# A change to a kernel

A Trainium2 kernel in Tile for eight cores. Each change is traced through the code before it is run; then its result is given, and at the end why.

## The inputs

From the reference program:

~~~python
kernel_name = 'mk_flamingo_gated_d1_seqx_r4_ed6da2'
~~~

The reference program's inputs, by name, type and shape, before any split over the cores:

~~~text
x: bfloat16 [8, 512, 512]
ctx_2048: bfloat16 [8, 1601, 512]
g_xattn: bfloat16 [1]
g_ffn: bfloat16 [1]
L0_xattn_wq: bfloat16 [512, 512]
L0_xattn_bq: bfloat16 [512]
L0_xattn_wkv: bfloat16 [1024, 512]
L0_xattn_bkv: bfloat16 [1024]
L0_xattn_wp: bfloat16 [512, 512]
L0_xattn_bp: bfloat16 [512]
L0_ffn_gate_w: bfloat16 [32, 512]
L0_ffn_gate_bias: bfloat16 [32]
L0_ffn_w1: bfloat16 [32, 512, 256]
L0_ffn_w2: bfloat16 [32, 256, 512]
L0_ffn_w3: bfloat16 [32, 512, 256]
L0_ffn_shared_gate: bfloat16 [512, 512]
L0_ffn_shared_up: bfloat16 [512, 512]
L0_ffn_shared_down: bfloat16 [512, 512]
~~~

## The kernel

This version passes the check below. Parts that the changes do not touch are left out, as marked.

~~~python
import numpy as np
import concourse.bass as bass
import concourse.tile as tile
from concourse import mybir
from concourse.replica_groups import get_cc_xor_peer_info
BF = mybir.dt.bfloat16
F16 = mybir.dt.float16
F32 = mybir.dt.float32
I32 = mybir.dt.int32
U32 = mybir.dt.uint32
ALU = mybir.AluOpType
ACTF = mybir.ActivationFunctionType
AX = mybir.AxisListType
PSUM = bass.MemoryType.PSUM
GROUPS = [list(range(8))]
MAGIC = 12582912.0
M = 1601
MT = 13
LAST = M - 12 * 128
NP = 6
LAG = 3
BG = 4
PWQ, PWP = 2, 21
AT = {1: (5, 6, 7, 7, 8, 8, 9, 10, 11, 12), 2: (13, 14, 15, 16, 17, 18, 19, 20, 21, 22), 3: (20, 21, 22, 23, 24, 25, 26, 27, 28, 29), 4: 31}
ORDER = ((1, 0), (1, 1), (1, 2), (1, 3), (2, 0), (3, 0), (2, 1), (3, 1), (2, 2), (3, 2), (2, 3), (3, 3))
SHIFT = 10.0
ALLAX = ("core_a", "core_b", "hbm")
def input_shard_spec():
    return {
        "x": (ALLAX, None, None),
        "ctx_2048": (ALLAX, None, None),
        "L0_ffn_w1": (ALLAX, None, None),
        "L0_ffn_w2": (ALLAX, None, None),
        "L0_ffn_w3": (ALLAX, None, None),
    }
def mrows(i):
    return 128 if i < 12 else LAST
def kernel(tc, ins, outs):
    nc = tc.nc
    V, A, G, T, SY = nc.vector, nc.scalar, nc.gpsimd, nc.tensor, nc.sync
# ... lines 41 to 43 left out
    cst_cm = tc.tile_pool(name="cst", bufs=1)
    cst = cst_cm.__enter__()
    wk_cm = tc.tile_pool(name="wk", bufs=2)
    wk = wk_cm.__enter__()
    sm_cm = tc.tile_pool(name="sm", bufs=4)
    sm = sm_cm.__enter__()
    att_cm = tc.tile_pool(name="att", bufs=1)
    att = att_cm.__enter__()
    ap_cm = tc.tile_pool(name="ap", bufs=2, reuse_waits="tile")
    ap = ap_cm.__enter__()
    hd_cm = tc.tile_pool(name="hd", bufs=1)
    hd = hd_cm.__enter__()
    cin = ins["ctx_2048"][0, :, :]
    xs = cst.tile([128, 4, 512], BF, name="xs")
    xin = ins["x"].rearrange("b (t p) c -> p (b t) c", p=128)
    wq = hd.tile([128, 4, 512], BF, name="wq")
    wqin = ins["L0_xattn_wq"].rearrange("(t p) c -> p t c", p=128)
    wqT = att.tile([128, 4, 512], BF, name="wqT", tag="wqT")
    wq0 = att.tile([128, 4, 256], BF, name="wq0")
    wk0 = att.tile([128, 4, 256], BF, name="wk0")
    wkvT = att.tile([128, 4, 1024], BF, name="wkvT", tag="wkvT")
    ctxT = att.tile([128, 4, MT * 128], BF, name="ctxT", tag="ctxT")
    wkvin = ins["L0_xattn_wkv"]
    ctx = hd.tile([128, 4, 512], BF, name="ctx")
    wkv = hd.tile([128, 512], BF, name="wkv")
    SY.dma_start(out=xs[:, 0, :], in_=xin[:, 0, :])
    A.dma_start(out=wq[:, 0, :], in_=wqin[:, 0, :])
# ... lines 71 to 77 left out
    bqc = cst.tile([128, 4], BF, name="bqc")
    gg = cst.tile([128, 2], BF, name="gg")
    with nc.allow_non_contiguous_dma(reason="bias columns"):
        A.dma_start(out=bqc[:], in_=ins["L0_xattn_bq"][:].rearrange("(t p) -> p t", p=128))
    with nc.allow_non_contiguous_dma(reason="last row"):
        SY.dma_start(out=ctxT[:, :, 1600:1601], in_=cin[1600:1601, :].rearrange("o (k p) -> p k o", p=128))
    bvb = cst.tile([128, 512], BF, name="bvb")
# ... lines 85 to 87 left out
    bpb = cst.tile([128, 512], BF, name="bpb")
    gbb = cst.tile([128, 32], BF, name="gbb")
    SY.dma_start(out=gbb[:], in_=ins["L0_ffn_gate_bias"][:].unsqueeze(0).to_broadcast([128, 32]))
    wp = hd.tile([128, 4, 512], BF, name="wp")
    gw = cst.tile([32, 512], BF, name="gw")
    SY.dma_start(out=gw[:], in_=ins["L0_ffn_gate_w"][:, :])
    nshift = cst.tile([128, 1], F32, name="nshift")
    V.memset(nshift[:], -SHIFT)
    warm = cst.tile([128, 1], F32, name="warm")
    A.activation(warm[:], nshift[:], ACTF.Exp)
    magic = cst.tile([128, 1], F32, name="magic")
    V.memset(magic[:], MAGIC)
    Di = cst.tile([128, 128], I32, name="Di")
    G.iota(Di[:], pattern=[[1, 128]], base=0, channel_multiplier=-1)
    mhalf = cst.tile([128, 1], F32, name="mhalf")
    G.memset(mhalf[:], -0.5)
    D = cst.tile([128, 128], BF, name="D")
    V.tensor_copy(D[:], Di[:])
    ident = cst.tile([128, 128], BF, name="ident")
    V.tensor_single_scalar(ident[:], D[:], 0.0, op=ALU.is_equal)
    ident32 = cst.tile([128, 128], F32, name="ident32")
    V.tensor_copy(ident32[:], ident[:])
    ones32 = cst.tile([128, 128], F32, name="ones32")
    G.memset(ones32[:], 1.0)
    tri = cst.tile([128, 128], BF, name="tri")
    ones = cst.tile([128, 128], BF, name="ones")
    it32i = cst.tile([128, 32], I32, name="it32i")
    G.iota(it32i[:], pattern=[[1, 32]], base=0, channel_multiplier=0)
    it32 = cst.tile([128, 32], F32, name="it32")
    pid = G.partition_id()
    spid = SY.partition_id()
    rowi = cst.tile([128, 1], I32, name="rowi")
    G.iota(rowi[:], pattern=[[0, 1]], base=0, channel_multiplier=1)
    rowf = cst.tile([128, 1], F32, name="rowf")
    zt = cst.tile([128, 128], BF, name="zt")
    dup = cst.tile([128, 2, 2, 2, 32], F32, name="dup")
    for pp_ in range(2):
        V.tensor_copy(dup[:, pp_], ident32[:, 64 * pp_:64 * pp_ + 64].rearrange("x (a d) -> x a d", d=32).unsqueeze(2).to_broadcast([128, 2, 2, 32]))
    lowi = cst.tile([128, 1], I32, name="lowi")
    V.tensor_single_scalar(lowi[:], rowi[:], 32, op=ALU.bitwise_and)
    nlow = cst.tile([128, 1], F32, name="nlow")
    V.tensor_copy(nlow[:], lowi[:])
    V.tensor_single_scalar(nlow[:], nlow[:], -1.0 / 32.0, op=ALU.mult)
    sb2 = cst.tile([128, 8, 2], F32, name="sb2")
    ggf = cst.tile([128, 2], F32, name="ggf")
    tg = cst.tile([128, 2], F32, name="tg")
    tgfh = cst.tile([128, 1], F32, name="tgfh")
    hall = nc.dram_tensor("hall", [4, 8, 128, 512], BF)
    yall = nc.dram_tensor("yall", [4096 + 128, 512], BF)
    tabi = cst.tile([128, 8, 8], I32, name="tabi")
    G.iota(tabi[:], pattern=[[1, 8], [-1, 8]], base=0, channel_multiplier=0)
    tab = cst.tile([128, 8, 8], F32, name="tab")
    m8 = cst.tile([128, 8], F32, name="m8")
    rbi = cst.tile([128, 8, 4], I32, name="rbi")
    G.iota(rbi[:], pattern=[[128, 8], [1024, 4]], base=0, channel_multiplier=0)
    rbt = cst.tile([128, 32], F32, name="rbt")
    ohA = cst.tile([128, 4, 4, 32], F32, name="ohA")
    lpA = cst.tile([128, 4, 4], F32, name="lpA")
    wA = cst.tile([128, 4, 4], F32, name="wA")
    rbA = cst.tile([128, 4, 4], F32, name="rbA")
    flag = cst.tile([128, 1], I32, name="flag")
    nbad = cst.tile([128, 1], F32, name="nbad")
    rzA = cst.tile([128, 4, 4, 4], F32, name="rzA")
    srcf = cst.tile([128, 4], F32, name="srcf")
    it128 = cst.tile([128, 128], BF, name="it128")
    idacc = cst.tile([128, 64], BF, name="idacc")
    sgw = cst.tile([128, 32], F32, name="sgw")
    amq = cst.tile([128, 4, 4], F32, name="amq")
    pidf = cst.tile([128, 1], F32, name="pidf")
    def tg_prep():
# ... lines 158 to 164 left out
        V.tensor_reduce(out=pidf[:], in_=m8[:], axis=AX.X, op=ALU.add)
# ... lines 166 to 171 left out
        G.tensor_copy(ggf[:], gg[:])
        A.activation(tg[:], ggf[:], ACTF.Tanh)
        G.tensor_single_scalar(tgfh[:], tg[:, 1:2], 0.5, op=ALU.mult)
    def run(*gens):
        gens = list(gens)
        while gens:
            for gn in list(gens):
                try:
                    next(gn)
                except StopIteration:
                    gens.remove(gn)
    def g_stats(src, tagp, res):
        st = sm.tile([128, 6], F32, name="st", tag="st" + tagp)
        V.bn_stats(st[:], src)
        yield
        mv = sm.tile([128, 2], F32, name="mv", tag="mv" + tagp)
        V.bn_aggr(mv[:], st[:])
        yield
        ve = sm.tile([128, 1], F32, name="ve", tag="ve" + tagp)
        V.tensor_single_scalar(ve[:], mv[:, 1:2], 1e-5, op=ALU.add)
        rstd = sm.tile([128, 1], F32, name="rstd", tag="rs" + tagp)
        G.tensor_tensor(out=rstd[:], in0=ve[:], in1=mhalf[:], op=ALU.pow)
        yield
        res["ln"] = (mv, rstd)
    def layer_stats(src, tagp):
        r = {}
        run(g_stats(src, tagp, r))
        return r["ln"]
    def round_clamp(src, inv, dst, eng):
        r1 = wk.tile([128, 512], F32, name="r1", tag="r1")
        if eng is A:
            A.activation(r1[:], src, ACTF.Identity, scale=inv, bias=magic[:])
        else:
            eng.tensor_scalar(out=r1[:], in0=src, scalar1=inv, scalar2=MAGIC, op0=ALU.mult, op1=ALU.add)
        for _ in range(1 if eng is V else 3):
            yield
        V.tensor_scalar(out=dst, in0=r1[:], scalar1=-MAGIC, scalar2=127.0, op0=ALU.add, op1=ALU.min)
        yield
    def diag_of(s):
        sdg = sm.tile([128, 128], F32, name="sdiag", tag="sdiag", bufs=4)
        V.tensor_single_scalar(sdg[:], ident32[:], s, op=ALU.mult)
        return sdg
    def g_quant(src, tagp, res):
        am = sm.tile([128, 1], F32, name="am", tag="am" + tagp)
        V.tensor_reduce(out=am[:], in_=src, axis=AX.X, op=ALU.max, apply_absolute_value=True)
# ... lines 217 to 220 left out
        inv = sm.tile([128, 1], F32, name="inv", tag="inv" + tagp)
# ... lines 222 to 224 left out
        s = sm.tile([128, 1], F32, name="s", tag="s" + tagp)
# ... lines 226 to 228 left out
    def quant_scale(src, tagp):
        r = {}
        run(g_quant(src, tagp, r))
        return r["q"]
    def weight_scale(wt, o0, o1, s, inv, tagp):
        n = o1 - o0
        am = sm.tile([128, n], F32, name="am", tag="wam" + tagp, bufs=1)
# ... lines 236 to 238 left out
        sh = sm.tile([128, n], BF, name="wsh", tag="wsh" + tagp, bufs=1)
        lo = sm.tile([128, n], F32, name="wlo", tag="wlo" + tagp, bufs=1)
        r = sm.tile([128, n], F32, name="wr", tag="wr" + tagp, bufs=1)
# ... lines 242 to 259 left out
        f = sm.tile([128, n], F32, name="wf", tag="wf" + tagp, bufs=1)
        V.scalar_tensor_tensor(out=f[:], in0=am[:], scalar=-(2.0 ** -25), in1=r[:], op0=ALU.mult, op1=ALU.is_gt)
# ... lines 262 to 264 left out
        V.scalar_tensor_tensor(out=f[:], in0=f[:], scalar=-2.0, in1=r[:], op0=ALU.mult, op1=ALU.add)
        yield
        V.tensor_scalar(out=f[:], in0=f[:], scalar1=2.0 ** -21, scalar2=1.0, op0=ALU.mult, op1=ALU.add)
# ... lines 268 to 270 left out
        V.scalar_tensor_tensor(out=inv, in0=inv, scalar=127.0, in1=f[:], op0=ALU.mult, op1=ALU.mult)
        yield
    q2 = att.tile([128, 8, 512], F16, name="q2", tag="q2")
    KT2 = att.tile([128, 8, MT * 128], F16, name="KT2", tag="KT2")
    Va = att.tile([128, MT, 16, 33], F16, name="Va", tag="Va")
    xqT = att.tile([128, 4, 512], BF, name="xqT", tag="xqT")
    sxb = att.tile([128, 512], F32, name="sxb")
    wpT = cst.tile([128, 4, 512], BF, name="wpT")
    swp = cst.tile([128, 512], F32, name="swp")
    gwT = cst.tile([128, 4, 32], F32, name="gwT")
    swq = cst.tile([128, 4, 2], F32, name="swq")
    V.tensor_copy(swq[:, :, 1], bqc[:])
    invq = cst.tile([128, 4], F32, name="invq")
    swpc = cst.tile([128, 4], F32, name="swpc")
    invp = cst.tile([128, 4], F32, name="invp")
    osb = [None] * 4
    base = cst.tile([128, 4, 512], F32, name="base")
    selb = cst.tile([128, 4, 32], BF, name="selb")
    ps_cm = tc.tile_pool(name="ps", bufs=2, space=PSUM)
    ps = ps_cm.__enter__()
    pS_cm = tc.tile_pool(name="pS", bufs=2, space=PSUM)
    pS = pS_cm.__enter__()
    pA_cm = tc.tile_pool(name="pA", bufs=2, space=PSUM)
    pA = pA_cm.__enter__()
    def transpose4(src_fn, dst, rows=128, eng=None, clamp=False):
        pt = ps.tile([128, 4, 128], src_fn(0).dtype, name="pt", tag="m")
        for k in range(4):
            T.transpose(pt[:, k, :rows], src_fn(k), ident[:rows, :rows])
        if clamp:
            V.tensor_single_scalar(dst, pt[:, :, :rows], -127.0, op=ALU.max)
        elif eng is A:
            A.copy(dst, pt[:, :, :rows])
        else:
            V.tensor_copy(dst, pt[:, :, :rows])
    def bcast_row(sdg, dst, scalar=None):
        psx = ps.tile([128, 128], F32, name="psx", tag="m")
        T.matmul(psx[:], ones32[:], sdg[:], start=True, stop=True)
        if scalar is None:
            V.tensor_copy(dst, psx[:])
        else:
            V.tensor_single_scalar(dst, psx[:], scalar, op=ALU.mult)
    pre = {}
    def wq_pre(o0, o1, eng):
        yield from weight_scale(wq, o0, o1, swq[:, o0:o1, 0], invq[:, o0:o1], "q%d" % o0)
        for o in range(o0, o1):
            wqd = wk.tile([128, 512], BF, name="wqd", tag="wqd%d" % o, bufs=1)
            yield from round_clamp(wq[:, o, :], invq[:, o:o + 1], wqd[:], eng)
            pre["wq", o] = wqd
            yield
    def wq_prep(o):
# ... lines 321 to 323 left out
        pt = ps.tile([128, 4, 128], BF, name="pt", tag="m")
# ... lines 325 to 330 left out
        pd = ps.tile([128, 2, 2], F32, name="pd", tag="m")
# ... lines 332 to 334 left out
    def wp_pre():
        yield from weight_scale(wp, 0, 4, swpc[:], invp[:], "p")
        for o in range(4):
            wpd = wk.tile([128, 512], BF, name="wpd", tag="wpd%d" % o, bufs=1)
            yield from round_clamp(wp[:, o, :], invp[:, o:o + 1], wpd[:], G)
            pre["wp", o] = (wpd, diag_of(swpc[:, o:o + 1]))
            yield
    def wp_prep(o):
        bg_done("pwp")
        wpd, sdg = pre["wp", o]
        transpose4(lambda k: wpd[:, k * 128:(k + 1) * 128], wpT[:, :, o * 128:(o + 1) * 128], clamp=True)
        bcast_row(sdg, swp[:, o * 128:(o + 1) * 128], tg[:, 0:1])
    def x_pre(t, eng):
        r = {}
        yield from g_stats(xs[:, t, :], "x", r)
        mv, rstd = r["ln"]
        xn = wk.tile([128, 512], F32, name="xn", tag="xn")
        V.tensor_scalar(out=xn[:], in0=xs[:, t, :], scalar1=mv[:, 0:1], scalar2=rstd[:], op0=ALU.subtract, op1=ALU.mult)
        yield
        yield from g_quant(xn[:], "x", r)
        s, inv = r["q"]
        xq = wk.tile([128, 512], BF, name="xq", tag="xq", bufs=4)
        yield from round_clamp(xn[:], inv[:], xq[:], eng)
        pre["x", t] = (diag_of(s[:]), xq)
    def x_prep(t):
        if t:
            bg_done("px%d" % t)
        sdg, xq = pre["x", t]
        transpose4(lambda k: xq[:, k * 128:(k + 1) * 128], xqT[:, :, t * 128:(t + 1) * 128], clamp=True)
        bcast_row(sdg, sxb[:, t * 128:(t + 1) * 128])
    def dup_cols(dst, src):
        dv = dst.rearrange("p k (h r d) -> p k h r d", r=2, d=32)
        for r in range(2):
            V.tensor_copy(dv[:, :, :, r, :], src.rearrange("p k (h d) -> p k h d", d=32))
    def q_dup(pr, t0, t1):
        n = (t1 - t0) * 128
        pq = ps.tile([128, 512], F32, name="pq", tag="m")
        for k in range(4):
            T.matmul(pq[:, :n], wq0[:, k, pr * 128:(pr + 1) * 128], xqT[:, k, t0 * 128:t1 * 128], start=(k == 0), stop=(k == 3))
        qf = wk.tile([128, 512], F32, name="qf", tag="qf", bufs=1)
        V.scalar_tensor_tensor(out=qf[:, :n], in0=pq[:, :n], scalar=sb2[:, pr, 0:1], in1=sxb[:, t0 * 128:t1 * 128], op0=ALU.mult, op1=ALU.mult)
        qh = wk.tile([128, 512], F16, name="qh", tag="qh")
        V.tensor_single_scalar(qh[:, :n], qf[:, :n], sb2[:, pr, 1:2], op=ALU.add)
        V.scalar_tensor_tensor(out=qf[:, :n], in0=qh[:, :n], scalar=nlow[:], in1=qf[:, :n], op0=ALU.mult, op1=ALU.add)
        V.tensor_single_scalar(q2[:, pr, t0 * 128:t1 * 128], qf[:, :n], sb2[:, pr, 1:2], op=ALU.add)
    def q_proj(g, t0, t1):
        n = (t1 - t0) * 128
        pq = ps.tile([128, 512], F32, name="pq", tag="m")
# ... lines 383 to 386 left out
        qf = wk.tile([128, 512], F32, name="qf", tag="qf", bufs=1)
        V.scalar_tensor_tensor(out=qf[:, :n], in0=pq[:, :n], scalar=swq[:, g, 0:1], in1=sxb[:, t0 * 128:t1 * 128], op0=ALU.mult, op1=ALU.mult)
        qh = wk.tile([128, 2, 512], F16, name="qh", tag="qh2")
        V.tensor_single_scalar(qh[:, 0, :n], qf[:, :n], swq[:, g, 1:2], op=ALU.add)
        V.scalar_tensor_tensor(out=qh[:, 1, :n], in0=qf[:, :n], scalar=swq[:, g, 1:2], in1=qh[:, 0, :n], op0=ALU.add, op1=ALU.subtract)
        for h in range(4):
            for r in range(2):
                p0 = 64 * (h % 2) + 32 * r
                G.dma_start(out=q2[p0:p0 + 32, 2 * g + h // 2, t0 * 128:t1 * 128], in_=qh[32 * h:32 * h + 32, r, :n])
    def k_dup(pr, c, eng=None):
        n = 512 if c < 3 else LAST
        pk = ps.tile([128, 512], F32, name="pk", tag="m")
        for k in range(4):
            if k == 2 and n > 128:
                yield True
            T.matmul(pk[:, :n], wk0[:, k, pr * 128:(pr + 1) * 128], ctxT[:, k, c * 512:c * 512 + n], start=(k == 0), stop=(k == 3))
        (A.copy if eng is A else V.tensor_copy)(KT2[:, pr, c * 512:c * 512 + n], pk[:, :n])
    ktg = {}
    def k_proj(g, c):
        n = 512 if c < 3 else LAST
        if c == 0:
            ktg[g] = att.tile([128, MT * 128], F16, name="KTg", tag="KTg", bufs=1)
        pk = ps.tile([128, 512], F32, name="pk", tag="m")
# ... lines 410 to 419 left out
    def v_proj(g, c):
        mts = list(range(c * 4, min(c * 4 + 4, MT)))
        r = 128 if c < 3 else LAST
        pv = ps.tile([128, 4, 128], F32, name="pv", tag="m")
        for j, i in enumerate(mts):
            if j == 2:
                yield True
            for k in range(4):
                T.matmul(pv[:r, j, :], ctxT[:, k, i * 128:i * 128 + r], wkvT[:, k, 512 + g * 128:512 + (g + 1) * 128], start=(k == 0), stop=(k == 3))
        n = len(mts)
        (A.copy if g == 0 else V.tensor_copy)(Va[:r, c * 4:c * 4 + n, g * 4:g * 4 + 4, 0:32], pv[:r, 0:n, :].rearrange("p j (h d) -> p j h d", d=32))
    SCALE = 1.0 / float(np.sqrt(32.0))
    side = []
    done = set()
    def add(tag, fn, *args, at=0):
        side.append((tag, fn, args, at))
    half = []
    def pop():
        if half:
            run(half.pop())
        elif side:
            gn = side[0][1](*side[0][2])
            if gn is not None and next(gn, None):
                half.append(gn)
                return
        else:
            return
        done.add(side.pop(0)[0])
    def need(*tags):
        for tag in tags:
            while tag not in done:
                assert side, tag
                pop()
    def base_prep():
        tbp = wk.tile([128, 512], F32, name="tbp", tag="xn")
        V.tensor_single_scalar(tbp[:], bpb[:], tg[:, 0:1], op=ALU.mult)
        yield
        for t in range(4):
            V.tensor_tensor(out=base[:, t, :], in0=xs[:, t, :], in1=tbp[:], op=ALU.add)
            for _ in range(4):
                yield
    mw = {}
    def gw_prep():
        transpose4(lambda k: gw[:, k * 128:(k + 1) * 128], gwT[:], rows=32)
        pw = ps.tile([128, 32], F32, name="pw", tag="m")
        for k in range(4):
            T.matmul(pw[:], ones32[:], gwT[:, k, :], start=(k == 0), stop=(k == 3))
        V.tensor_copy(sgw[:], pw[:])
    def expert_tiles():
        mw["w"] = (att.tile([128, 4, 4, 256], BF, name="w1", tag="wkvT"), mw["pool"].tile([128, 4, 2, 512], BF, name="w2", tag="w2"),
                   att.tile([128, 4, 4, 256], BF, name="w3", tag="ctxT"))
        w1, w2, w3 = mw["w"]
        for e in range(4):
            SY.dma_start(out=w1[:, e], in_=ins["L0_ffn_w1"][e].rearrange("(k p) f -> p k f", p=128))
            SY.dma_start(out=w3[:, e], in_=ins["L0_ffn_w3"][e].rearrange("(k p) f -> p k f", p=128))
            SY.dma_start(out=w2[:, e], in_=ins["L0_ffn_w2"][e].rearrange("(k p) f -> p k f", p=128))
    def expert_weights():
        bg_done("base")
        hd_cm.__exit__(None, None, None)
        mw["cm"] = tc.tile_pool(name="mw", bufs=1)
        mw["pool"] = mw["cm"].__enter__()
        expert_tiles()
        sh["sd"] = mw["pool"].tile([128, 4, 512], BF, name="sd")
        SY.dma_start(out=sh["sd"][:], in_=ins["L0_ffn_shared_down"].rearrange("(t p) c -> p t c", p=128))
    def ffn_weights():
        sh["sg"] = att.tile([128, 4, 512], BF, name="sg", tag="xqT")
        sh["su"] = att.tile([128, 4, 512], BF, name="su", tag="wqT")
        for n in ("sg", "su"):
            SY.dma_start(out=sh[n][:], in_=ins["L0_ffn_shared_" + {"sg": "gate", "su": "up"}[n]].rearrange("(t p) c -> p t c", p=128))
    sh = {}
    def run_(fn, *a):
        run(fn(*a))
    pt = ps.tile([128, 4, 128], BF, name="pt", tag="m")
# ... lines 493 to 495 left out
    for r in range(2):
        A.copy(wd[:, :, :, r, :], pt[:].rearrange("p k (h d) -> p k h d", d=32))
    for i in range(4):
        transpose4(lambda k: ctx[:, i, k * 128:(k + 1) * 128], ctxT[:, :, i * 128:(i + 1) * 128], eng=A)
# ... lines 500 to 508 left out
    def bg(tag, gn):
        bgs.append([tag, gn, 0])
# ... lines 511 to 527 left out
    def bg_done(tag):
        while tag not in done:
            assert bgs, tag
            bg_step(1)
    def chain(*items):
        for tag, gn in items:
            yield from gn
            done.add(tag)
# ... lines 536 to 568 left out
    def load_late(i):
        if i == 0:
            SY.dma_start(out=wq[:, 1:4, :], in_=wqin[:, 1:4, :])
        else:
            SY.dma_start(out=bpb[:], in_=ins["L0_xattn_bp"][:].unsqueeze(0).to_broadcast([128, 512]))
            SY.dma_start(out=wp[:], in_=ins["L0_xattn_wp"].rearrange("(t p) c -> p t c", p=128))
    def qtag(g, qt):
        if g == 0:
            return ("q00", "q01", "q02", "q02")[qt]
        return "q%d0" % g
# ... lines 579 to 583 left out
    live = {}
    def unit_S(u):
        g, qt, c, pair = u
        need(qtag(g, qt))
        need("kd%d" % g if g else "k0%d" % c)
        mts = list(range(c * 4, min(c * 4 + 4, MT)))
        r = 128 if c < 3 else LAST
        S = pS.tile([128, 2, 512], F32, name="S", tag="S")
        for j, (mi, p) in enumerate([(mi, pair) for mi in mts] if pair < 2 else [(mts[0], 0), (mts[0], 1)]):
            for a in range(2):
                T.matmul(S[:r, a, j * 128:(j + 1) * 128], KT2[64 * a:64 * a + 64, 2 * g + p, mi * 128:mi * 128 + r],
                         q2[64 * a:64 * a + 64, 2 * g + p, qt * 128:(qt + 1) * 128], start=True, stop=True, skip_group_check=True)
        live[u] = S
    def unit_exp(u):
        g, qt, c, pair = u
        n = 512 if c < 3 else 256
        r = 128 if c < 3 else LAST
        S = live[u]
        P = ap.tile([128, 2, 512], F16, name="P", tag="P", bufs=NP)
        A.activation(P[:r, :, :n], S[:r, :, :n], ACTF.Exp, scale=SCALE, bias=nshift[:r, :])
        live[u] = P
    def unit_AV(u):
# ... lines 606 to 609 left out
        if c == 0 and pair == 0:
            if g:
                avs[(g, qt)] = pA.tile([128, 4, 33], F32, name="av", tag="av")[:]
            elif qt % 2 == 0:
                t2 = pA.tile([128, 2, 4, 33], F32, name="av", tag="av")
                avs[(0, qt)], avs[(0, qt + 1)] = t2[:, 0], t2[:, 1]
        av = avs[(g, qt)]
        P = live.pop(u)
# ... lines 618 to 623 left out
        if c == 3:
            if osb[qt] is None:
                osb[qt] = ap.tile([128, 512], F32, name="osb", tag="osb%d" % qt, bufs=1)
# ... lines 627 to 633 left out
    def tail(t):
# ... lines 635 to 638 left out
        oq = ap.tile([128, 512], BF, name="oq", tag="oq", bufs=1)
# ... lines 640 to 643 left out
        z["oqT"] = ap.tile([128, 4, 128], BF, name="oqT", tag="oqT", bufs=1)
# ... lines 645 to 647 left out
        po = ps.tile([128, 512], F32, name="po", tag="m")
# ... lines 649 to 652 left out
        xt = wk.tile([128, 512], F32, name="xt", tag="xn")
        V.scalar_tensor_tensor(out=xt[:], in0=po[:], scalar=z["s"][:], in1=swp[:], op0=ALU.mult, op1=ALU.mult)
        yield
        x1 = base[:, t, :]
        V.tensor_tensor(out=x1, in0=xt[:], in1=x1, op=ALU.add)
        yield
        z["x1"] = x1
        yield 2
        ph = ps.tile([128, 4, 128], F32, name="ph", tag="m")
        for k in range(4):
            if k == 2 and t < 3:
                yield 1
            T.transpose(ph[:, k, :], x1[:, k * 128:(k + 1) * 128], ident32[:])
        hT32 = ap.tile([128, 4, 128], F32, name="hT32", tag="hT32", bufs=1)
        st = sm.tile([128, 6], F32, name="st", tag="sth")
        V.bn_stats(st[:], x1)
        yield
        V.tensor_copy(hT32[:], ph[:])
        yield
        mv = sm.tile([128, 2], F32, name="mv", tag="mvh")
        V.bn_aggr(mv[:], st[:])
        yield
        ve = sm.tile([128, 1], F32, name="ve", tag="veh")
        V.tensor_single_scalar(ve[:], mv[:, 1:2], 1e-5, op=ALU.add)
        rstd = sm.tile([128, 1], F32, name="rstd", tag="rsh")
        G.tensor_tensor(out=rstd[:], in0=ve[:], in1=mhalf[:], op=ALU.pow)
        nm = sm.tile([128, 1], F32, name="nmh", tag="nmh")
        V.tensor_single_scalar(nm[:], mv[:, 0:1], -1.0, op=ALU.mult)
        yield 2
        pg = ps.tile([128, 32], F32, name="pg", tag="m")
        for k in range(4):
            T.matmul(pg[:], hT32[:, k, :], gwT[:, k, :], start=(k == 0), stop=(k == 3))
        hr = sm.tile([128, 1], F32, name="hr", tag="hrh")
        V.tensor_single_scalar(hr[:], rstd[:], 0.5, op=ALU.mult)
        yield
        sc = sm.tile([128, 32], F32, name="sc", tag="sc")
        V.scalar_tensor_tensor(out=sc[:], in0=sgw[:], scalar=nm[:], in1=pg[:], op0=ALU.mult, op1=ALU.add)
        yield
        A.activation(sc[:], sc[:], ACTF.Tanh, scale=hr[:])
        hb = z.get("hb") or ap.tile([128, 512], BF, name="hb", tag="hb%d" % t, bufs=1)
        V.tensor_scalar(out=hb[:], in0=x1, scalar1=mv[:, 0:1], scalar2=rstd[:], op0=ALU.subtract, op1=ALU.mult)
        z["hb"] = hb
        yield "hb"
        z["sc"] = sc
        sc = z["sc"]
        V.tensor_scalar(out=sc[:], in0=sc[:], scalar1=0.5, scalar2=0.5, op0=ALU.mult, op1=ALU.add)
        yield
        scb = sm.tile([128, 32], F32, name="scb", tag="scb")
        V.tensor_tensor(out=scb[:], in0=sc[:], in1=gbb[:], op=ALU.add)
        yield
        srt = sm.tile([128, 4, 8], F32, name="srt", tag="srt")
        for gi in range(4):
            V.max(out=srt[:, gi, :], in_=scb[:, gi * 8:(gi + 1) * 8])
        gs = sm.tile([128, 8], F32, name="gs", tag="gs")
        V.memset(gs[:], -3.0e38)
        yield
        V.tensor_tensor(out=gs[:, 0:4], in0=srt[:, :, 0], in1=srt[:, :, 1], op=ALU.add)
        yield
        gsr = sm.tile([128, 8], F32, name="gsr", tag="gsr")
        V.max(out=gsr[:], in_=gs[:])
        yield
        gix = sm.tile([128, 8], U32, name="gix", tag="gix")
        V.max_index(out=gix[:], in_max=gsr[:], in_values=gs[:])
        yield
        gixf = sm.tile([128, 2], F32, name="gixf", tag="gixf")
        V.tensor_copy(gixf[:], gix[:, 0:2])
        yield
        gm = sm.tile([128, 2, 4], F32, name="gm", tag="gm")
        V.tensor_tensor(out=gm[:], in0=it32[:, 0:4].unsqueeze(1).to_broadcast([128, 2, 4]), in1=gixf[:].unsqueeze(2).to_broadcast([128, 2, 4]), op=ALU.is_equal)
        yield
        gmask = sm.tile([128, 4], F32, name="gmask", tag="gmask")
        V.tensor_tensor(out=gmask[:], in0=gm[:, 0, :], in1=gm[:, 1, :], op=ALU.add)
        yield
        tmp = sm.tile([128, 32], F32, name="tmp", tag="tmp")
        V.tensor_tensor(out=tmp[:].rearrange("p (g e) -> p g e", e=8), in0=scb[:].rearrange("p (g e) -> p g e", e=8), in1=gmask[:].unsqueeze(2).to_broadcast([128, 4, 8]), op=ALU.mult)
        yield
        tv = sm.tile([128, 8], F32, name="tv", tag="tv")
        V.max(out=tv[:], in_=tmp[:])
        yield
        tix = sm.tile([128, 8], U32, name="tix", tag="tix")
        V.max_index(out=tix[:], in_max=tv[:], in_values=tmp[:])
        yield
        tixf = sm.tile([128, 4], F32, name="tixf", tag="tixf")
# ... lines 736 to 738 left out
        V.tensor_tensor(out=oh, in0=it32[:].unsqueeze(1).to_broadcast([128, 4, 32]), in1=tixf[:].unsqueeze(2).to_broadcast([128, 4, 32]), op=ALU.is_equal)
        yield
        V.tensor_reduce(out=selb[:, t, :], in_=oh.rearrange("p k e -> p e k"), axis=AX.X, op=ALU.max)
        yield
        rk = sm.tile([128, 4, 32, 2], BF, name="rk", tag="rk", bufs=1)
# ... lines 744 to 749 left out
        pp = ps.tile([128, 32], F32, name="pp", tag="m")
        for u in range(t + 1):
            T.matmul(pp[:], tri[:] if u == t else ones[:], selb[:, u, :], start=(u == 0), stop=(u == t))
        pk = sm.tile([128, 4, 32], F32, name="pk2", tag="pk2", bufs=1)
        V.tensor_tensor(out=pk[:], in0=oh, in1=pp[:].unsqueeze(1).to_broadcast([128, 4, 32]), op=ALU.mult)
        yield
        lp = lpA[:, t]
        V.tensor_reduce(out=lp, in_=pk[:], axis=AX.X, op=ALU.add)
        yield
        OHp = ap.tile([128, 4, 128], BF, name="OHp", tag="h32", bufs=1)
        V.tensor_tensor(out=OHp[:], in0=it128[:].unsqueeze(1).to_broadcast([128, 4, 128]), in1=lp.unsqueeze(2).to_broadcast([128, 4, 128]), op=ALU.is_equal)
        yield
        yield 2
        pi = ps.tile([128, 64], F32, name="pi", tag="m")
# ... lines 764 to 768 left out
            V.tensor_tensor(out=idacc[:], in0=pi[:], in1=idacc[:], op=ALU.add)
        yield 1
        hT = z.get("hT") or ap.tile([128, 4, 128], BF, name="hT", tag="hT%d" % t, bufs=1)
        transpose4(lambda k: z["hb"][:, k * 128:(k + 1) * 128], hT[:])
        z["hT"] = hT
        yield
        ww = sm.tile([128, 4, 32], F32, name="ww", tag="ww", bufs=1)
        V.tensor_tensor(out=ww[:], in0=oh, in1=sc[:].unsqueeze(1).to_broadcast([128, 4, 32]), op=ALU.mult)
        yield
        wts = wA[:, t]
        V.tensor_reduce(out=wts, in_=ww[:], axis=AX.X, op=ALU.add)
        yield
        wsum = sm.tile([128, 1], F32, name="wsum", tag="wsum")
        V.tensor_reduce(out=wsum[:], in_=wts, axis=AX.X, op=ALU.add)
        yield
        V.tensor_single_scalar(wsum[:], wsum[:], 1e-20, op=ALU.add)
        yield
        V.reciprocal(wsum[:], wsum[:])
        yield
        V.scalar_tensor_tensor(out=wsum[:], in0=wsum[:], scalar=2.0, in1=tg[:, 1:2], op0=ALU.mult, op1=ALU.mult)
        yield
        V.tensor_single_scalar(wts, wts, wsum[:], op=ALU.mult)
        yield
        rbk = sm.tile([128, 4, 32], F32, name="rbk", tag="ww", bufs=1)
        V.tensor_tensor(out=rbk[:], in0=oh, in1=rbt[:].unsqueeze(1).to_broadcast([128, 4, 32]), op=ALU.mult)
        yield
        V.tensor_reduce(out=rbA[:, t], in_=rbk[:], axis=AX.X, op=ALU.add)
        yield
    def safe_attention():
        idh = ap.tile([128, 128], F16, name="idh", tag="P", bufs=NP)
        V.tensor_copy(idh[:], ident[:])
        for qt in range(4):
            osb[qt] = ap.tile([128, 512], F32, name="osb", tag="osb%d" % qt, bufs=1)
            for h in range(16):
                p0, pr, g = 64 * (h % 2), h // 2, h // 4
                qh = q2[p0:p0 + 64, pr, qt * 128:(qt + 1) * 128]
                mx = sm.tile([128, 4], F32, name="mx", tag="mx")
                for c in range(4):
                    n = 512 if c < 3 else LAST
                    S = pM.tile([128, 512], F32, name="S1", tag="s", bufs=2)
                    T.matmul(S[:, :n], qh, KT2[p0:p0 + 64, pr, c * 512:c * 512 + n], start=True, stop=True)
                    V.tensor_reduce(out=mx[:, c:c + 1], in_=S[:, :n], axis=AX.X, op=ALU.max)
                nm = sm.tile([128, 1], F32, name="nm", tag="nm")
                V.tensor_reduce(out=nm[:], in_=mx[:], axis=AX.X, op=ALU.max)
                V.tensor_single_scalar(nm[:], nm[:], -SCALE, op=ALU.mult)
                av = pM.tile([128, 33], F32, name="av1", tag="pob")
                for c in range(4):
                    n = 512 if c < 3 else LAST
                    S = pM.tile([128, 512], F32, name="S2", tag="s", bufs=2)
                    T.matmul(S[:, :n], qh, KT2[p0:p0 + 64, pr, c * 512:c * 512 + n], start=True, stop=True)
                    P = ap.tile([128, 512], F16, name="P1", tag="P", bufs=NP)
                    A.activation(P[:, :n], S[:, :n], ACTF.Exp, scale=SCALE, bias=nm[:])
                    pt = ps.tile([128, 4, 128], F16, name="pt1", tag="m")
                    mts = list(range(c * 4, min(c * 4 + 4, MT)))
                    r = 128 if c < 3 else LAST
                    for j, mi in enumerate(mts):
                        T.transpose(pt[:r, j, :], P[:, j * 128:j * 128 + r], idh[:])
                    PT = ap.tile([128, 4, 128], F16, name="PT", tag="P", bufs=NP)
                    V.tensor_copy(PT[:r, :len(mts), :], pt[:r, :len(mts), :])
                    for j, mi in enumerate(mts):
                        T.matmul(av[:], PT[:r, j, :], Va[:r, mi, h, :], start=(mi == 0), stop=(mi == MT - 1))
                rs = sm.tile([128, 1], F32, name="rsz", tag="rsz")
                V.reciprocal(rs[:], av[:, 32:33])
                V.scalar_tensor_tensor(out=osb[qt][:, h * 32:(h + 1) * 32], in0=av[:, 0:32], scalar=rs[:], in1=bvb[:, h * 32:(h + 1) * 32], op0=ALU.mult, op1=ALU.add)
                if h % 4 == 3:
                    V.tensor_reduce(out=amq[:, qt, g:g + 1], in_=osb[qt][:, g * 128:(g + 1) * 128], axis=AX.X, op=ALU.max, apply_absolute_value=True)
    def check_rows():
        okf = sm.tile([128, 64], F32, name="okf", tag="okf", bufs=1)
        rv = rzA[:].rearrange("p a b c -> p (a b c)")
        V.tensor_single_scalar(okf[:], rv, 1e-9, op=ALU.is_ge)
        V.scalar_tensor_tensor(out=okf[:], in0=rv, scalar=2000.0, in1=okf[:], op0=ALU.is_le, op1=ALU.mult)
        okm = sm.tile([128, 1], F32, name="okm", tag="okm", bufs=1)
        V.tensor_reduce(out=okm[:], in_=okf[:], axis=AX.X, op=ALU.min)
        V.tensor_scalar(out=okm[:], in0=okm[:], scalar1=-1.0, scalar2=1.0, op0=ALU.mult, op1=ALU.add)
        pf = pM.tile([128, 1], F32, name="pf", tag="c")
        T.matmul(pf[:], ones32[:], okm[:], start=True, stop=True)
        V.tensor_copy(nbad[:], pf[:])
    def shared(t):
        z = zs[t]
        p1 = pM.tile([128, 4, 128], F32, name="p1", tag="s", bufs=2)
        for f in range(4):
            for k in range(4):
                T.matmul(p1[:, f, :], sh["sg"][:, k, f * 128:(f + 1) * 128], z["hT"][:, k, :], start=(k == 0), stop=(k == 3))
        p2 = pM.tile([128, 4, 128], F32, name="p2", tag="ph" if t else "s", bufs=2)
        for f in range(4):
            for k in range(4):
                T.matmul(p2[:, f, :], sh["su"][:, k, f * 128:(f + 1) * 128], z["hT"][:, k, :], start=(k == 0), stop=(k == 3))
        th = wk.tile([128, 4, 128], F32, name="th", tag="qh2")
        A.activation(th[:], p1[:], ACTF.Tanh, scale=0.5)
        yield
        V.scalar_tensor_tensor(out=th[:], in0=th[:], scalar=1.0, in1=p1[:], op0=ALU.add, op1=ALU.mult)
        yield
        gt = ap.tile([128, 4, 128], BF, name="gt", tag="gt")
        V.tensor_tensor(out=gt[:], in0=p2[:], in1=th[:], op=ALU.mult)
        yield
        p3 = pM.tile([128, 512], F32, name="p3", tag="pob" if t else "s", bufs=1 if t else 2)
        for f in range(4):
            T.matmul(p3[:], gt[:, f, :], sh["sd"][:, f, :], start=(f == 0), stop=(f == 3))
        V.scalar_tensor_tensor(out=base[:, t, :], in0=p3[:], scalar=tgfh[:], in1=z["x1"], op0=ALU.mult, op1=ALU.add)
        yield
    NU = len(units)
    def after_AV(u):
        g, qt, c, pair = u
        if (g, c) == (3, 3) and qt < 3:
            need("mw")
            bg("tail%d" % qt, tail(qt))
    unit_S(units[0])
    unit_S(units[1])
    for n in range(NU):
        pr = n // 2
        unit_exp(units[n])
        if n + 2 < NU:
            unit_S(units[n + 2])
        unit_AV(units[n])
        after_AV(units[n])
        if n == 2 * PWQ + 1:
            load_late(0)
            bg("pwq", wq_pre(1, 4, G))
        if n == 2 * PWP + 1:
            load_late(1)
            bg("pwp", wp_pre())
        if n == 2 * PWP + 9:
            bg("base", base_prep())
        if half:
            pop()
            bg_step(BG)
        else:
            bg_step(BG)
            if side and side[0][3] <= pr:
                pop()
                if half and pr < 13:
                    pop()
    while side:
        pop()
    while len(bgs) > 1:
        bg_step(1)
    tail2 = bgs[0][1] if bgs else iter(())
    pA_cm.__exit__(None, None, None)
    pS_cm.__exit__(None, None, None)
    pM_cm = tc.tile_pool(name="pM", bufs=1, space=PSUM)
    pM = pM_cm.__enter__()
    kept = {}
    def keep(name, shape, dt):
        if name not in kept:
            kept[name] = cst.tile(shape, dt, name=name)
        return kept[name]
    def seq(*gens):
        for gn in gens:
            yield from gn
    def finish(redo):
        if redo:
            safe_attention()
            run(base_prep())
            zs.clear()
            for t in range(3):
                run(tail(t))
            ffn_weights()
            expert_tiles()
        w1, w2, w3 = mw["w"]
        filler = [shared(t) for t in range(4)]
        def fill(*ts):
            for t in ts:
                next(filler[t], None)
        cnt = keep("cnt", [128, 33], F32)
        own = keep("own", [128, 8, 4], F32)
        call = keep("call", [128, 8, 33], F32)
        idv = keep("idv", [128, 8, 4, 2], BF)
        with tc.collective(replica_groups=GROUPS, shared_outs=[hall[t] for t in range(4)] + [own[:], call[:], idv[:]], sems=7) as cc:
            def send_h(t):
                cc.remote_dma_broadcast_einops(hall[t], zs[t]["hb"][:], remote_sem=cc.sems[t], repeat="R p f -> S R p f")
            for t in range(3):
                if "hb" in zs[t]:
                    send_h(t)
            late = "hb" not in zs[2]
            def tail2_rest():
                for _ in range(8):
                    yield
                for ev in tail2:
                    if ev == "hb" and late:
                        send_h(2)
                    yield
            def last_tail():
                for ev in tail(3):
                    if ev == "hb":
                        send_h(3)
                        if not redo:
                            check_rows()
                    if ev == "selb":
                        pc = pM.tile([128, 32], F32, name="pc", tag="c")
                        for u in range(4):
                            T.matmul(pc[:], ones[:], selb[:, u, :], start=(u == 0), stop=(u == 3))
                        V.tensor_copy(cnt[:, 0:32], pc[:])
                        cc.remote_dma_broadcast_einops(own[:], cnt[:, 0:32].rearrange("p (a b) -> p a b", b=4), remote_sem=cc.sems[4], rearrange="R p S f -> S p R f")
                    yield
            run(last_tail(), *([] if redo else [tail2_rest()]))
            V.tensor_copy(cnt[:, 32:33], nbad[:])
            cc.remote_dma_broadcast_einops(idv[:].rearrange("p s i c -> p s (i c)"), idacc[:].rearrange("p (s f) -> p s f", s=8), remote_sem=cc.sems[5], rearrange="R p S f -> S p R f")
            cc.remote_dma_broadcast_einops(call[:], cnt[:], remote_sem=cc.sems[6], repeat="R p f -> S p R f")
            for t in range(3):
                cc.wait_inc(cc.sems[t], 16, acquire=[hall[t]])
            cc.wait_inc(cc.sems[4], 16, acquire=[own[:]])
            cc.wait_inc(cc.sems[5], 16, acquire=[idv[:]])
            cc.wait_inc(cc.sems[3], 16, acquire=[hall[3]])
            cc.wait_inc(cc.sems[6], 16, acquire=[call[:]])
        ms2 = tc.manual_schedule(engines={mybir.EngineType.PE, mybir.EngineType.SP, mybir.EngineType.Pool, mybir.EngineType.DVE})
        ms2.__enter__()
        sums = [keep("sum%d" % j, [128, 12, 4], F32) for j in range(3)]
        for j in range(3):
            V.memset(sums[j][:, 0:4, :], 0.0)
        for j in range(3):
            sh_ = 1 << j
            src = sums[j - 1] if j else None
            if j == 0:
                V.tensor_copy(sums[0][:, 4:5, :], own[:, 0:1, :])
                V.tensor_tensor(out=sums[0][:, 5:12, :], in0=own[:, 1:8, :], in1=own[:, 0:7, :], op=ALU.add)
            else:
                V.tensor_tensor(out=sums[j][:, 4:12, :], in0=src[:, 4:12, :], in1=src[:, 4 - sh_:12 - sh_, :], op=ALU.add)
        bs = sums[2][:, 3:11, :]
        pm = pM.tile([128, 4, 2], F32, name="pm", tag="c")
        obs = [ap.tile([128, 512], BF, name="ob%d" % i, tag="osb%d" % i, bufs=1) for i in range(4)]
        hflat = hall[:, :, :, :].rearrange("t b p f -> (t b p) f")
        Xa = att.tile([128, 3, 512], BF, name="Xa", tag="KTg")
        Xb = att.tile([128, 512], BF, name="Xb", tag="sxb")
        X = [Xa[:, 0, :], Xa[:, 1, :], Xa[:, 2, :], Xb[:, :]]
        S8 = [None] * 4
        def shift(i):
            S8[i] = ap.tile([128, 8, 128], BF, name="S8", tag="P", bufs=NP)
            V.tensor_tensor(out=S8[i][:], in0=D[:].unsqueeze(1).to_broadcast([128, 8, 128]), in1=bs[:, :, i:i + 1].to_broadcast([128, 8, 128]), op=ALU.is_equal)
        def ids(i):
            for b in range(8):
                T.matmul(pm[:, i, :], S8[i][:, b, :], idv[:, b, i, :], start=(b == 0), stop=(b == 7), skip_group_check=True)
        def rows(i):
            mt = sm.tile([128, 2], F32, name="mt", tag="mt")
            V.tensor_copy(mt[:], pm[:, i, :])
            tki = sm.tile([128, 1], I32, name="tki", tag="tki")
            V.scalar_tensor_tensor(out=tki[:], in0=mt[:, 0:1], scalar=128.0, in1=mt[:, 1:2], op0=ALU.mult, op1=ALU.add)
            G.indirect_dma_start(out=X[i], out_offset=None, in_=hflat, in_offset=bass.IndirectOffsetOnAxis(ap=tki[:, 0:1], axis=0),
                                 bounds_check=4095, oob_is_err=False)
        fill(0)
        for i in range(3):
            shift(i)
        fill(0)
        for i in range(3):
            ids(i)
        rows(0)
        rows(1)
        shift(3)
        ids(3)
        fill(0)
        rows(2)
        rows(3)
        fill(0)
        def expert(i):
            xe = ap.tile([128, 4, 128], BF, name="xe", tag="P", bufs=NP)
            transpose4(lambda k: X[i][:, k * 128:(k + 1) * 128], xe[:])
            yield
            ph = pM.tile([128, 4, 128], F32, name="ph", tag="ph", bufs=2)
            for f in range(2):
                for k in range(4):
                    T.matmul(ph[:, f, :], w1[:, i, k, f * 128:(f + 1) * 128], xe[:, k, :], start=(k == 0), stop=(k == 3))
            for f in range(2):
                for k in range(4):
                    T.matmul(ph[:, 2 + f, :], w3[:, i, k, f * 128:(f + 1) * 128], xe[:, k, :], start=(k == 0), stop=(k == 3))
            eth = ap.tile([128, 2, 128], F32, name="eth", tag="P", bufs=NP)
            A.activation(eth[:], ph[:, 0:2, :], ACTF.Tanh, scale=0.5)
            esl = ap.tile([128, 2, 128], F32, name="esl", tag="P", bufs=NP)
            V.scalar_tensor_tensor(out=esl[:], in0=eth[:], scalar=1.0, in1=ph[:, 0:2, :], op0=ALU.add, op1=ALU.mult)
            eg = ap.tile([128, 2, 128], BF, name="eg", tag=["oq", "oqT"][i % 2], bufs=1)
            V.scalar_tensor_tensor(out=eg[:], in0=esl[:], scalar=0.5, in1=ph[:, 2:4, :], op0=ALU.mult, op1=ALU.mult)
            yield
            pob = pM.tile([128, 512], F32, name="pob", tag="pob")
            for f in range(2):
                T.matmul(pob[:], eg[:, f, :], w2[:, i, f, :], start=(f == 0), stop=(f == 1))
            A.copy(obs[i][:], pob[:])
            yield
        ex = [expert(i) for i in range(4)]
        yv = yall[0:4096, :].rearrange("(i s p) f -> i s p f", i=4, s=8)
        with tc.collective(replica_groups=GROUPS, shared_outs=[yv[i] for i in range(4)], sems=4) as cc:
            for n, i in enumerate((0, 1, 0, 2, 1, 0, 3, 2, 1, 3, 2, 3)):
                next(ex[i])
                if n in (5, 8, 10, 11):
                    cc.remote_dma_broadcast_einops(yv[i], obs[i][:], remote_sem=cc.sems[i], repeat="R p f -> S R p f")
            for i in range(4):
                cc.wait_inc(cc.sems[i], 16, acquire=[yv[i]])
        Bo = keep("Bo", [128, 32], F32)
        cm8 = ap.tile([128, 8, 32], F32, name="cm8", tag="h32", bufs=1)
        V.tensor_tensor(out=cm8[:], in0=call[:, :, 0:32], in1=m8[:].unsqueeze(2).to_broadcast([128, 8, 32]), op=ALU.mult)
        V.tensor_reduce(out=Bo[:], in_=cm8[:].rearrange("p b e -> p e b"), axis=AX.X, op=ALU.add)
        pB = ap.tile([128, 16, 32], F32, name="pB", tag="hT32", bufs=1)
        V.tensor_tensor(out=pB[:], in0=ohA[:].rearrange("p t k e -> p (t k) e"), in1=Bo[:].unsqueeze(1).to_broadcast([128, 16, 32]), op=ALU.mult)
        pos = keep("pos", [128, 16], F32)
        V.tensor_reduce(out=pos[:], in_=pB[:], axis=AX.X, op=ALU.add)
        V.tensor_tensor(out=pos[:], in0=pos[:], in1=lpA[:].rearrange("p t k -> p (t k)"), op=ALU.add)
        drop = keep("drop", [128, 16], F32)
        V.tensor_scalar(out=drop[:], in0=pos[:], scalar1=127.5, scalar2=4096.0, op0=ALU.is_gt, op1=ALU.mult)
        V.scalar_tensor_tensor(out=pos[:], in0=pos[:], scalar=127.0, in1=rbA[:].rearrange("p t k -> p (t k)"), op0=ALU.min, op1=ALU.add)
        yix = keep("yix", [128, 16], I32)
        V.tensor_tensor(out=yix[:], in0=drop[:], in1=pos[:], op=ALU.max)
        fin = [ap.tile([128, 512], BF, name="fin%d" % t, tag="hT%d" % t, bufs=1) for t in range(4)]
        gat = {}
        def gather(t, k0=0, k1=4):
            for k in range(k0, k1):
                if k % 2 == 0:
                    gat[t, k // 2] = ap.tile([128, 2, 512], BF, name="gat", tag="P", bufs=NP) if t < 3 else att.tile([128, 2, 512], BF, name="gat", tag=["sxb", "KTg"][k // 2])
                G.indirect_dma_start(out=gat[t, k // 2][:, k % 2, :], out_offset=None, in_=yall[:, :], in_offset=bass.IndirectOffsetOnAxis(ap=yix[:, 4 * t + k:4 * t + k + 1], axis=0),
                                     bounds_check=4223, oob_is_err=False)
        def combine(t):
            for k in range(4):
                V.scalar_tensor_tensor(out=base[:, t, :] if k < 3 else fin[t][:], in0=gat[t, k // 2][:, k % 2, :], scalar=wA[:, t, k:k + 1], in1=base[:, t, :], op0=ALU.mult, op1=ALU.add)
        def to_rank0(cc, sem, parts):
            for arm in tc.SwitchCoreId([mybir.EngineType.Pool]):
                me = arm.logical % 8
                peer = get_cc_xor_peer_info(arm.logical, me, node_id_4=arm.node_id_4)
                for dst, src in parts if me else ():
                    cc.remote_dma(dst[:, me, :], src, remote_sem=sem, pid=peer.peer_pid, routing_id=peer.peer_routing_id, dma_engine_mask=peer.peer_dma_mask)
                if me == 0:
                    cc.wait_entry_barrier(synchronizes=[dst[:] for dst, _ in parts])
                    n = sum(bin(get_cc_xor_peer_info(arm.logical + r, r, node_id_4=arm.node_id_4).peer_dma_mask).count("1") for r in range(1, 8))
                    cc.wait_inc(sem, n * len(parts), acquire=[dst[:] for dst, _ in parts])
        ov = out.rearrange("r (t p) h -> t p r h", p=128)
        fall = [att.tile([128, 8, 512], BF, name="fall0", tag="ctxT"), att.tile([128, 8, 512], BF, name="fall1", tag="wkvT"), mw["pool"].tile([128, 8, 512], BF, name="fall2", tag="w2"),
                att.tile([128, 8, 256], BF, name="fall3", tag="xqT"), att.tile([128, 8, 256], BF, name="fall4", tag="wqT")]
        fill(1, 2, 1, 1, 1, 3, 2, 2, 2, 3, 3, 3)
        gather(0)
        gather(1)
        with tc.collective(replica_groups=GROUPS, shared_outs=[f[:] for f in fall], sems=4, alternate_barrier_sems=True) as cc:
            for t in range(4):
                combine(t)
                to_rank0(cc, cc.sems[t], [(fall[t], fin[t][:])] if t < 3 else [(fall[3], fin[3][:, 0:256]), (fall[4], fin[3][:, 256:512])])
                if t < 2:
                    gather(t + 2)
        with tc.If(spid == 0):
            for t in range(3):
                SY.dma_start(out=ov[t][:, 0], in_=fin[t][:])
                SY.dma_start(out=ov[t][:, 1:8], in_=fall[t][:, 1:8])
            for j in range(2):
                SY.dma_start(out=ov[3][:, 1:8, j * 256:(j + 1) * 256], in_=fall[3 + j][:, 1:8])
            SY.dma_start(out=ov[3][:, 0], in_=fin[3][:])
        ms2.__exit__(None, None, None)
    finish(False)
    sm_f = sm.tile([128, 1], F32, name="smf", tag="smf", bufs=1)
    V.tensor_reduce(out=sm_f[:], in_=kept["call"][:, :, 32], axis=AX.X, op=ALU.add)
    V.tensor_copy(flag[:], sm_f[:])
    rbad = nc.values_load(flag[0:1, 0:1], min_val=0, max_val=1024)
    with tc.If(rbad > 0):
        finish(True)
    ms_cm.__exit__(None, None, None)
    for cm in (pM_cm, ps_cm, mw["cm"], ap_cm, att_cm, sm_cm, wk_cm, cst_cm):
        cm.__exit__(None, None, None)
~~~

## The check

Each version is built for the chip and then run in the instruction-level simulator with its race detector on. The run must end, and the outputs must be finite and agree with the reference within bounds. A version can fail by a data race, a semaphore race, a deadlock, NaN or inf, wrong values, a read of memory that it has not written, or a refusal by the build. The simulator fills memory that was never written with NaN and refuses most reads of bytes that still belong to an earlier tile. Tile gives a tile its slot at its first write; tiles of one tag take their slots in the order in which the code first writes them, while other ready work may be reordered; a deadlock over slots is found when the kernel is built.

## Change 1, to the kernel above

~~~diff
--- before.py
+++ after.py
@@ -855,16 +855,22 @@
                 T.matmul(p2[:, f, :], sh["su"][:, k, f * 128:(f + 1) * 128], z["hT"][:, k, :], start=(k == 0), stop=(k == 3))
         th = wk.tile([128, 4, 128], F32, name="th", tag="qh2")
         A.activation(th[:], p1[:], ACTF.Tanh, scale=0.5)
-        yield
-        V.scalar_tensor_tensor(out=th[:], in0=th[:], scalar=1.0, in1=p1[:], op0=ALU.add, op1=ALU.mult)
-        yield
+        c1 = wk.tile([128, 4, 128], F32, name="c1", tag="qf", bufs=1)
+        A.copy(c1[:], p1[:])
+        c2 = wk.tile([128, 4, 128], F32, name="c2", tag="qh2")
+        A.copy(c2[:], p2[:])
+        yield
+        A.activation(th[:], th[:], ACTF.Identity, bias=ones32[:, 0:1])
+        G.tensor_tensor(out=c1[:], in0=th[:], in1=c1[:], op=ALU.mult)
         gt = ap.tile([128, 4, 128], BF, name="gt", tag="gt")
-        V.tensor_tensor(out=gt[:], in0=p2[:], in1=th[:], op=ALU.mult)
+        G.tensor_tensor(out=gt[:], in0=c2[:], in1=c1[:], op=ALU.mult)
         yield
         p3 = pM.tile([128, 512], F32, name="p3", tag="pob" if t else "s", bufs=1 if t else 2)
         for f in range(4):
             T.matmul(p3[:], gt[:, f, :], sh["sd"][:, f, :], start=(f == 0), stop=(f == 3))
-        V.scalar_tensor_tensor(out=base[:, t, :], in0=p3[:], scalar=tgfh[:], in1=z["x1"], op0=ALU.mult, op1=ALU.add)
+        sb = wk.tile([128, 512], F32, name="sb", tag="qf", bufs=1)
+        A.activation(sb[:], p3[:], ACTF.Copy, scale=tgfh[:])
+        G.tensor_tensor(out=base[:, t, :], in0=sb[:], in1=z["x1"], op=ALU.add)
         yield
     NU = len(units)
     def after_AV(u):
@@ -948,9 +954,11 @@
                         send_h(2)
                     yield
             def last_tail():
+                fill(0)
                 for ev in tail(3):
                     if ev == "hb":
                         send_h(3)
+                        fill(0, 0, 1)
                         if not redo:
                             check_rows()
                     if ev == "selb":
@@ -1004,20 +1012,18 @@
             V.scalar_tensor_tensor(out=tki[:], in0=mt[:, 0:1], scalar=128.0, in1=mt[:, 1:2], op0=ALU.mult, op1=ALU.add)
             G.indirect_dma_start(out=X[i], out_offset=None, in_=hflat, in_offset=bass.IndirectOffsetOnAxis(ap=tki[:, 0:1], axis=0),
                                  bounds_check=4095, oob_is_err=False)
-        fill(0)
+        fill(1, 2)
         for i in range(3):
             shift(i)
-        fill(0)
         for i in range(3):
             ids(i)
         rows(0)
         rows(1)
         shift(3)
         ids(3)
-        fill(0)
         rows(2)
         rows(3)
-        fill(0)
+        fill(1, 2)
         def expert(i):
             xe = ap.tile([128, 4, 128], BF, name="xe", tag="P", bufs=NP)
             transpose4(lambda k: X[i][:, k * 128:(k + 1) * 128], xe[:])
@@ -1088,7 +1094,7 @@
         ov = out.rearrange("r (t p) h -> t p r h", p=128)
         fall = [att.tile([128, 8, 512], BF, name="fall0", tag="ctxT"), att.tile([128, 8, 512], BF, name="fall1", tag="wkvT"), mw["pool"].tile([128, 8, 512], BF, name="fall2", tag="w2"),
                 att.tile([128, 8, 256], BF, name="fall3", tag="xqT"), att.tile([128, 8, 256], BF, name="fall4", tag="wqT")]
-        fill(1, 2, 1, 1, 1, 3, 2, 2, 2, 3, 3, 3)
+        fill(2, 3, 3, 3)
         gather(0)
         gather(1)
         with tc.collective(replica_groups=GROUPS, shared_outs=[f[:] for f in fall], sems=4, alternate_barrier_sems=True) as cc:
~~~

### Trace

1. The hunks, in order.
 - `shared(t)`: the two DVE operations on `p1` and `p2` become ACT copies into `c1` (tag `qf`, `bufs=1`) and `c2` (tag `qh2`, two slots from `wk`), an in-place ACT Identity on `th`, and two Pool multiplies giving `gt`. The final DVE operation becomes an ACT scale of `p3` into `sb` (tag `qf`, `bufs=1`) and a Pool add into `base[:, t, :]`. Four yields become three.
 - `last_tail`: `fill(0)` at the start, and `fill(0, 0, 1)` at the `"hb"` event.
 - After `ms2.__enter__()`: four `fill(0)` calls become two `fill(1, 2)` calls.
 - Before the gathers, the twelve-entry fill becomes `fill(2, 3, 3, 3)`.

2. Do the trip counts still finish each generator? The new `shared` has three stages.
 - t=0: one call at the start of `last_tail` and two at `hb`, so three.
 - t=1: one at `hb` and one in each `fill(1, 2)`, so three.
 - t=2: one in each `fill(1, 2)` and one in the last fill, so three.
 - t=3: three in the last fill.
 Every stage is issued, and `combine(t)` comes after all of them in the code.

3. Are the inputs of the moved stages present? `while len(bgs) > 1: bg_step(1)` leaves at most one background generator, which becomes `tail2`, so tails 0 and 1 are meant to have ended, with `z["hT"] = hT` and `z["x1"] = x1` set. (`bg_step` is not printed.) `shared(2)` starts only after `run(last_tail(), ...)`. On the redo path the three tails are run first. `sh["sd"]` is written in `expert_weights`, reached by `need("mw")`. `sh["sg"]` and `sh["su"]` are set in `ffn_weights`; the lines that queue it are left out, but the printed lines after `while side: pop()` do not call it before `finish(False)`, so it has to be queued earlier. This does not settle against the change.

4. Operands. `c1`, `c2`, `th`, `sb`, `gt`, `base` and `x1` are all SBUF, so no Pool operation touches PSUM, which the Trainium skill's PSUM page forbids to GpSimd. ACT reads `p1`, `p2` and `p3`, which is allowed. The bias `ones32[:, 0:1]` is a written [128, 1] column of 1.0, giving `tanh + 1`. The scale `tgfh[:]` is [128, 1], written in `tg_prep`. Algebra: `(th+1)*p1*p2`, then `p3*tgfh + x1`, the same as before. Whether the builder takes a pointer scale with `ACTF.Copy` is not shown here; the ScalarE page gives scale as immediate or per-partition pointer.

5. PSUM slots. t=0 takes `p1`, `p2`, `p3` from tag `s` (2 slots); `p3` reuses the slot of `p1` after Tanh and the copy into `c1` have read it. t=1 and t=2 take `p1` from `s`, `p2` from `ph` (2 slots) and `p3` from `pob` (1 slot). The `p1` and `p2` readers are all in stage 1, so these slots free early. The experts' `ph` and `pob` tiles come later in code. No PSUM cycle appears here.

6. SBUF tag `qh2` (two slots). Each stage 1 takes `th` and `c2`; both are last read in stage 2 of the same t. t=0 ends before t=1 begins; in the first `fill(1, 2)`, stage 2 of t=1 comes before stage 1 of t=2. So `th2` and `c2_2` wait on readers already issued. Closed by that order. Sizes: `th`, `c2` and the old `qh` are 2048 bytes each per partition, so the slot does not grow.

7. SBUF tag `qf` has one slot of 2048 bytes, now shared by `c1` (stages 1 to 2) and `sb` (stage 3). First writes in code order:
 - at `last_tail` start: `c1_0`;
 - at `hb`: stage 2 reads `c1_0` for the last time, stage 3 writes `sb_0` and reads it in the Pool add; then `c1_1`;
 - first `fill(1, 2)`: stage 2 of t=1 reads `c1_1` for the last time; stage 1 of t=2 writes `c1_2`;
 - second `fill(1, 2)`: stage 3 of t=1 writes `sb_1`; only after it does stage 2 of t=2 read `c1_2`.
 Up to `c1_2` each holder's last reader is issued before the next holder. The last pair breaks that pattern.

8. Can the last pair still resolve by reordering? `sb_1` is the tile after `c1_2` in the tag, so `A.activation(sb[:], p3[:], ACTF.Copy, scale=tgfh[:])` for t=1 needs the slot released by `c1_2`. The last reader of `c1_2` is the Pool line `G.tensor_tensor(out=gt[:], in0=c2[:], in1=c1[:], op=ALU.mult)` for t=2. On Pool, the code issues first `G.tensor_tensor(out=base[:, t, :], in0=sb[:], in1=z["x1"], op=ALU.add)` for t=1, which reads `sb_1`, and then the two multiplies for t=2.

9. Pool is not free to swap them: `ms2 = tc.manual_schedule(engines={... Pool ...})` was entered before both fills, which fixes Pool to code order, and the Trainium skill's PSUM page calls the GpSimd queue strict FIFO. The cycle is therefore: base add (t=1) waits for `sb_1`; `sb_1` waits for the `qf` slot; the slot waits for the `gt` multiply (t=2); that multiply stands behind the base add on Pool. ACT is absent from the ms2 set, but moving the t=2 Identity ahead on ACT does not help, since the blocked edge lies on Pool.

10. Remaining places. The last `fill(2, 3, 3, 3)` writes `sb_2` after `c1_2` is read, then `c1_3`, read before `sb_3`: no overlap between iterations there. `gt` has two slots in `ap`; `gt_1` and `gt_2` fit. The `base` rows written early for t=0 come after the reads of tail 0.

11. Weighing: the counts, operands, PSUM slots and `qh2` hold. The single `qf` slot, held by `c1_2` while `sb_1` is requested ahead of the reader that frees it on an in-order Pool queue, does not depend on timing. The forecast is a slot deadlock, found when the kernel is built. The pointer scale with Copy is only a lesser doubt.

Verdict before the run: it deadlocks (chance of passing: 4 in 100).

### Result

The version deadlocked.

~~~text
concourse.bass_interp.DeadlockException: Deadlock detected!
Tile sb_4004 (needed by I-4005, InstActivation from kernel.py::872) is waiting for a slot of tag 'qf' of pool 'wk' (bufs=1); all of that tag's slots are held by c1_3927.
Tile pob_4080 (needed by I-4081, InstMatmult from kernel.py::1047) is waiting for a slot of tag 'pob' (without tag= or offset=, a tile's tag is its name) of pool 'pM' (bufs=1); all of that tag's slots are held by p3_3999.
If the tiles on a line above must be live at the same time, raise bufs= for their tag or give some of them another tag.
Core 0, ins I-4006, InstTensorTensor from kernel.py::873 deadlocked waiting for instruction I-4005, InstActivation from kernel.py::872 to complete in instruction I-4006
Core 0, ins I-4008, InstTensorTensor from kernel.py::864 deadlocked waiting for instruction I-4006, InstTensorTensor from kernel.py::873 to start in instruction I-4008
Core 0, ins I-4010, InstTensorTensor from kernel.py::866 deadlocked waiting for instruction I-4008, InstTensorTensor from kernel.py::864 to complete in instruction I-4010
Core 0, ins I-4011, InstRemoteDMABroadcastHostgenTriggerAnt from kernel.py::1052 deadlocked waiting for instruction I-4010, InstTensorTensor from kernel.py::866 to start in instruction I-4011
Core 0, ins I-4012, InstRegisterAlu from kernel.py::1052 deadlocked waiting for instruction I-4011, InstRemoteDMABroadcastHostgenTriggerAnt from kernel.py::1052 to start in instruction I-4012
Core 0, ins I-4082, InstMatmult from kernel.py::1047 deadlocked waiting for instruction I-4081, InstMatmult from kernel.py::1047 to start in instruction I-4082
Core 0, ins I-4083, InstTensorCopy from kernel.py::1048 deadlocked waiting for instruction I-4082, InstMatmult from kernel.py::1047 to complete in instruction I-4083
[cut]
~~~

## Trying a fix

Steps 7 to 9 found this: `sb_4004` is `sb_1`, `c1_3927` is `c1_2`, I-4006 the base add and I-4008 the first multiply behind it. Issuing t=2's second stage before t=1's third supplies the missing release; the other fills already have that order.

~~~diff
--- before.py
+++ after.py
@@ -1024,5 +1024,5 @@
         rows(2)
         rows(3)
-        fill(1, 2)
+        fill(2, 1)
         def expert(i):
             xe = ap.tile([128, 4, 128], BF, name="xe", tag="P", bufs=NP)
~~~

Both t=2 multiplies now precede the t=1 base add on Pool, so `qf` is free when `sb_1` is written, and `p3_1` then leaves `pob` for the experts. The two live `gt` tiles fit two slots; no space is added and every generator keeps three calls. The remaining risk is a second fault in the earlier fills, or in the pointer scale with Copy, that the deadlock hid. It looks small. Chance of passing: 86 in 100.

The patched version passed the check.

The pass confirms that the order of two stages closes the deadlock, and that nothing behind it failed; the patched version was not run on a chip. The swap cures the fault and keeps every moved operation. It gives up issuing stage 3 of t=1 before stage 2 of t=2, so `sb_1` now waits for both multiplies of t=2. The printed code shows no other fill to mend.

## Why change 1 failed

A tile that waits for a slot needs the holder's last reader to be issued ahead of whatever, on an in-order engine, waits for that tile. The rule comes from the one slot of `qf`, from Pool being listed in `manual_schedule`, and from the message. Before the change `shared` used no `qf` tile: `V.scalar_tensor_tensor` and `V.tensor_tensor` read `p1`, `p2` and `p3` straight from PSUM, so stages of different t could alternate without sharing that slot.

On a chip. The build stops while the instructions are being ordered, so no program exists and nothing reaches a chip.

The trace in hindsight. The forecast was right and its cause is the reported one. Steps 7 to 9 decided it. Recounted: `c1` and `sb` are 512 fp32, 2048 bytes per partition, and each of the three stages is called once per t, which the patched version keeps.

Step 5 is false in "The experts' `ph` and `pob` tiles come later in code" for t=2 in part: its stage 3, which takes `p3` from `pob`, stands in `fill(2, 3, 3, 3)`, after the experts, as does all of t=3. Its conclusion that PSUM adds no cycle of its own stands; the `pob` wait in the message is a consequence of `qf`.

Step 3 rested on the left-out `bg_step` and queueing lines. The patched version keeps `ACTF.Copy` with a pointer scale, which settles step 4's doubt for the build and the simulator.

To carry over. When interleaved generators share the slots of a tag and an engine is held to code order, list the tag's first writes across all generators. Check that no holder's last reader stands, on such an engine, behind an instruction that waits on the next tile in its slot.
